# A change to a kernel

A Trainium2 kernel in Tile for eight cores. Each change is traced through the code before it is run; then its result is given, and at the end why.

## The inputs

From the reference program:

~~~python
kernel_name = 'mk_adaln_d1_jaxref_r8_d9799a'
~~~

The reference program's inputs, by name, type and shape, before any split over the cores:

~~~text
L0_attn_x: bfloat16 [8, 512, 128]
L0_attn_Wq: bfloat16 [128, 1024]
L0_attn_Wk: bfloat16 [128, 1024]
L0_attn_Wv: bfloat16 [128, 1024]
L0_attn_Wo: bfloat16 [1024, 128]
L0_attn_rel_emb: bfloat16 [32, 16]
L0_ffn_gate_w: bfloat16 [2, 128]
L0_ffn_w1: bfloat16 [2, 128, 512]
L0_ffn_b1: bfloat16 [2, 512]
L0_ffn_w2: bfloat16 [2, 512, 128]
L0_ffn_b2: bfloat16 [2, 128]
L0_ffn_sw1: bfloat16 [128, 512]
L0_ffn_sb1: bfloat16 [512]
L0_ffn_sw2: bfloat16 [512, 128]
L0_ffn_sb2: bfloat16 [128]
L0_c: bfloat16 [8, 128]
L0_wmod: bfloat16 [128, 768]
~~~

## The kernel

This version passes the check below.

~~~python
import numpy as np
import ml_dtypes
from concourse import mybir
import concourse.bass as bass
from concourse.kernels.custom_comms.mesh import tile_mesh_allgather_device
BF = mybir.dt.bfloat16
HF = mybir.dt.float16
F32 = mybir.dt.float32
AF = mybir.ActivationFunctionType
ALU = mybir.AluOpType
AX = mybir.AxisListType
BUCKET_STARTS = [0, 1, 2, 3, 4, 5, 6, 7, 8, 12, 16, 23, 32, 46, 64, 91]
ALPHA = 3.5
def input_shard_spec():
    b = ("core_a", "core_b", "hbm")
    return {"L0_attn_x": (b, None, None), "L0_c": (b, None)}
def _bucket(d):
    n = -d
    base = 16 if n < 0 else 0
    n = abs(n)
    return base + sum(1 for s in BUCKET_STARTS[1:] if n >= s)
def kernel(tc, ins, outs):
    nc = tc.nc
    x_d, c_d = ins["L0_attn_x"], ins["L0_c"]
    out_d = outs[0]
    groups = [list(range(8))]
    oh = np.zeros((32, 512 + 128), np.float32)
    for i in range(511):
        oh[_bucket(255 - i), i] += 1.0
        oh[15, i] -= 1.0
    oh[31, 512:] += 1.0
    oh[15, 512:] -= 1.0
    oh_d = nc.inline_tensor(oh.astype(ml_dtypes.bfloat16), name="oh_tab")
    eye = np.eye(128, dtype=np.float32)
    id_d = nc.inline_tensor(np.concatenate([eye, eye[::-1]], 1).astype(ml_dtypes.bfloat16), name="id_tab")
    with tc.sbuf_pool(name="const", bufs=1) as cp, tc.sbuf_pool(name="work", bufs=2) as wp, \
            tc.psum_pool(name="ps", bufs=1) as ps:
        def mm(out, lhsT, rhs, start, stop, **kw):
            return nc.tensor.matmul(out, lhsT, rhs, start=start, stop=stop, **kw)
        def misc(shape, dtype=F32):
            return ps.tile(shape, dtype, name="m", tag="m", bufs=2)
        def big(dtype=F32, shape=(128, 1024)):
            return ps.tile(list(shape), dtype, name="S", tag="S", bufs=3)
        x = cp.tile([128, 4, 128], BF, name="x")
        nc.sync.dma_start(out=x[:], in_=x_d[0].rearrange("(b p) d -> p b d", p=128))
        rows = cp.tile([15, 128], BF, name="rows")
        nc.scalar.dma_start(out=rows[14:15, :], in_=c_d[:, :])
        rel = cp.tile([32, 16], BF, name="rel")
        nc.scalar.dma_start(out=rel[:], in_=ins["L0_attn_rel_emb"][:, :])
        idt = cp.tile([128, 256], BF, name="idt")
        nc.sync.dma_start(out=idt[:], in_=id_d[:, :])
        flip = idt[:, 128:256]
        idh = cp.tile([128, 128], HF, name="idh")
        nc.gpsimd.tensor_copy(idh[:], idt[:, 0:128])
        ident = idh[:]
        oht = cp.tile([32, 640], BF, name="oht")
        nc.scalar.dma_start(out=oht[:], in_=oh_d[:, :])
        wmod = cp.tile([128, 6, 128], BF, name="wmod")
        nc.scalar.dma_start(out=wmod[:], in_=ins["L0_wmod"].rearrange("k (s d) -> k s d", s=6))
        wq = cp.tile([128, 1024], BF, name="wq")
        wk = cp.tile([128, 1024], BF, name="wk")
        wv = cp.tile([128, 1024], BF, name="wv")
        nc.sync.dma_start(out=wq[:], in_=ins["L0_attn_Wq"][:, :])
        nc.sync.dma_start(out=wk[:], in_=ins["L0_attn_Wk"][:, :])
        nc.sync.dma_start(out=wv[:], in_=ins["L0_attn_Wv"][:, :])
        nc.scalar.dma_start(out=rows[0:8, :], in_=ins["L0_ffn_b1"].rearrange("e (c p) -> (e c) p", p=128))
        nc.scalar.dma_start(out=rows[8:12, :], in_=ins["L0_ffn_sb1"].rearrange("(c p) -> c p", p=128))
        nc.scalar.dma_start(out=rows[12:14, :], in_=ins["L0_ffn_gate_w"][:, :])
        wo = cp.tile([128, 8, 128], BF, name="wo")
        nc.sync.dma_start(out=wo[:], in_=ins["L0_attn_Wo"].rearrange("(c p) d -> p c d", p=128))
        w1 = cp.tile([128, 3, 512], BF, name="w1")
        nc.sync.dma_start(out=w1[:, 0:2, :], in_=ins["L0_ffn_w1"].rearrange("e d h -> d e h"))
        nc.sync.dma_start(out=w1[:, 2, :], in_=ins["L0_ffn_sw1"][:, :])
        w2 = cp.tile([128, 12, 128], BF, name="w2")
        nc.sync.dma_start(out=w2[:, 0:8, :], in_=ins["L0_ffn_w2"].rearrange("e (c p) d -> p (e c) d", p=128))
        nc.sync.dma_start(out=w2[:, 8:12, :], in_=ins["L0_ffn_sw2"].rearrange("(c p) d -> p c d", p=128))
        b2 = cp.tile([1, 3, 128], BF, name="b2")
        nc.scalar.dma_start(out=b2[:, 0:2, :], in_=ins["L0_ffn_b2"].rearrange("(o e) d -> o e d", o=1))
        nc.scalar.dma_start(out=b2[:, 2, :], in_=ins["L0_ffn_sb2"].rearrange("(o d) -> o d", o=1))
        epsc = cp.tile([128, 1], F32, name="epsc")
        nc.vector.memset(epsc[:], 1e-5)
        ones = cp.tile([128, 128], F32, name="ones")
        nc.gpsimd.memset(ones[:], 1.0)
        onesb = cp.tile([1, 128], BF, name="onesb")
        nc.gpsimd.memset(onesb[:], 1.0)
        v = cp.tile([128, 4, 16, 65], HF, name="v")
        nc.gpsimd.memset(v[:, :, :, 64:65], 1.0)
        warm = cp.tile([128, 1], F32, name="warm")
        nc.scalar.activation(warm[:], epsc[:], AF.Ln)
        def layernorm_stats(src_blocks, n, tag):
            st = wp.tile([128, n, 6], F32, name="st" + tag)
            mv = wp.tile([128, n, 2], F32, name="mv" + tag)
            for i, s in enumerate(src_blocks):
                nc.vector.bn_stats(st[:, i, :], s)
                nc.vector.bn_aggr(mv[:, i, :], st[:, i, :])
            lv = wp.tile([128, n, 1], F32, name="lv" + tag)
            nc.scalar.activation(lv[:], mv[:, :, 1:2], AF.Ln, bias=epsc[:])
            rs = wp.tile([128, n, 1], F32, name="rs" + tag)
            nc.scalar.activation(rs[:], lv[:], AF.Exp, scale=-0.5)
            return mv, rs
        mv, rs = layernorm_stats([x[:, b, :] for b in range(4)], 4, "1")
        xn = cp.tile([128, 4, 128], HF, name="xn")
        for b in range(4):
            nc.vector.tensor_scalar(xn[:, b, :], x[:, b, :], mv[:, b, 0:1], rs[:, b, :], ALU.subtract, ALU.mult)
        rT_p = misc([128, 16], BF)
        nc.tensor.transpose(rT_p[:, 0:15], rows[:], idt[0:15, 0:15])
        rT = cp.tile([128, 15], F32, name="rT")
        nc.vector.tensor_copy(rT[:], rT_p[:, 0:15])
        cc = rT[:, 14:15]
        en = cp.tile([128, 1], F32, name="en")
        cl = cp.tile([128, 1], F32, name="cl")
        nc.vector.tensor_scalar(cl[:], cc, -80.0, None, ALU.max)
        nc.scalar.activation(en[:], cl[:], AF.Exp, scale=-1.0)
        nc.vector.tensor_scalar(en[:], en[:], 1.0, None, ALU.add)
        sg = cp.tile([128, 1], F32, name="sg")
        nc.vector.reciprocal(sg[:], en[:])
        sc = cp.tile([128, 1], F32, name="sc")
        nc.vector.tensor_tensor(sc[:], sg[:], cc, ALU.mult)
        shl = cp.tile([128, 2], BF, name="shl")
        nc.vector.tensor_copy(shl[:, 0:1], sc[:])
        nc.vector.tensor_tensor(shl[:, 1:2], sc[:], shl[:, 0:1], ALU.subtract)
        modc_p = misc([128, 4])
        for j, s in enumerate((0, 1, 3, 4)):
            for t in range(2):
                mm(modc_p[:, j:j + 1], wmod[:, s, :], shl[:, t:t + 1], t == 0, t == 1)
        modc = cp.tile([128, 4], F32, name="modc")
        nc.vector.tensor_copy(modc[:], modc_p[:])
        nc.vector.tensor_scalar(modc[:, 1::2], modc[:, 1::2], 1.0, None, ALU.add)
        sa, ca1, sb, cb1 = (modc[:, j:j + 1] for j in range(4))
        hT_p = misc([128, 512], HF)
        for b in range(4):
            nc.tensor.transpose(hT_p[:, b * 128:(b + 1) * 128], xn[:, b, :], ident)
        hT = cp.tile([128, 512], HF, name="hT")
        nc.vector.tensor_scalar(hT[:], hT_p[:], ca1, sa, ALU.mult, ALU.add)
        sq = cp.tile([128, 2, 8, 32], F32, name="sq")
        nc.scalar.activation(sq[:, 0], wq[:].rearrange("k (p s f) -> k p s f", p=8, f=4)[:, :, :, 0], AF.Square, scale=ca1)
        nc.scalar.activation(sq[:, 1], wk[:].rearrange("k (p s f) -> k p s f", p=8, f=4)[:, :, :, 0], AF.Square, scale=ca1)
        sqr = cp.tile([128, 16], F32, name="sqr")
        nc.vector.tensor_reduce(sqr[:].rearrange("k (a p) -> k a p", a=2), sq[:], AX.X, ALU.add)
        ss_p = misc([128, 16])
        mm(ss_p[:], ones[:], sqr[:], True, True)
        ss = cp.tile([128, 16], F32, name="ss")
        nc.vector.tensor_copy(ss[:], ss_p[:])
        pr = cp.tile([128, 8], F32, name="pr")
        nc.vector.tensor_tensor(pr[:], ss[:, 0:8], ss[:, 8:16], ALU.mult)
        lpr = cp.tile([128, 8], F32, name="lpr")
        tiny = cp.tile([128, 1], F32, name="tiny")
        nc.gpsimd.memset(tiny[:], 1e-30)
        nc.scalar.activation(lpr[:], pr[:], AF.Ln, bias=tiny[:])
        sgm = cp.tile([128, 8], F32, name="sgm")
        nc.scalar.activation(sgm[:], lpr[:], AF.Exp, scale=0.5)
        nshift = cp.tile([128, 8], F32, name="nshift")
        nc.vector.tensor_scalar(nshift[:], sgm[:], -ALPHA * 2.0 / 8.0, None, ALU.mult)
        L_p = misc([16, 512])
        mm(L_p[:, 0:511], rel[:], oht[:, 0:511], True, True)
        L = cp.tile([16, 512], BF, name="L")
        nc.vector.tensor_copy(L[:, 0:511], L_p[:, 0:511])
        L_dram = nc.dram_tensor("L_dram", [16, 512], BF)
        nc.sync.dma_start(out=L_dram[:, 0:511], in_=L[:, 0:511])
        T = [cp.tile([128, 2, 346], BF, name=f"T{p}") for p in range(8)]
        for p in range(8):
            src = bass.AP(L_dram, 2 * p * 512, [[1, 128], [512, 2], [1, 346]])
            eng = nc.sync if p % 2 == 0 else nc.scalar
            eng.dma_start(out=T[p][:], in_=src)
        d_p = misc([128, 16])
        mm(d_p[:], oht[:, 512:640], rel[:], True, True)
        ed = cp.tile([128, 16, 1], F32, name="ed")
        nc.scalar.activation(ed[:, :, 0], d_p[:], AF.Exp)
        QT = [[None, None] for _ in range(8)]
        KT = [None] * 8
        def proj_k(p):
            t = misc([128, 512])
            mm(t[:], wk[:, p * 128:(p + 1) * 128], hT[:], True, True)
            KT[p] = cp.tile([128, 512], HF, name=f"KT{p}")
            nc.vector.tensor_copy(KT[p][:], t[:])
        def proj_q(p, hf):
            t = misc([128, 256])
            mm(t[:], wq[:, p * 128:(p + 1) * 128], hT[:, hf * 256:hf * 256 + 256], True, True)
            QT[p][hf] = cp.tile([128, 256], HF, name=f"QT{p}_{hf}")
            nc.vector.tensor_copy(QT[p][hf][:], t[:])
        def proj_v(b):
            t = big()
            for i in range(2):
                mm(t[:, i * 512:(i + 1) * 512], hT[:, b * 128:(b + 1) * 128], wv[:, i * 512:(i + 1) * 512], True, True)
            (nc.vector.tensor_copy if b % 2 else nc.scalar.copy)(v[:, b, :, 0:64], t[:].rearrange("k (h d) -> k h d", d=64))
        vp = cp.tile([128, 2, 16, 65], HF, name="vp")
        def make_vp():
            for i in range(2):
                nc.gpsimd.tensor_tensor(vp[:, i], v[:, 2 + i], ed[:].to_broadcast([128, 16, 65]), ALU.mult)
        R = cp.tile([128, 2, 8, 4], F32, name="R")
        BAND = [{}, {}]
        for hf in range(2):
            for kb in range(4):
                lo = max(hf * 256, (kb - 1) * 128)
                hi = min(hf * 256 + 256, kb * 128 + 218)
                if hi > lo:
                    BAND[hf][kb] = (lo - hf * 256, lo - kb * 128 + 128, hi - lo)
        ctxn = [cp.tile([128, 2, 1024], HF, name=f"ctxn{h}") for h in range(2)]
        def attn_unit(hf, p, j):
            S = big()
            for i in range(2):
                kb = 2 * j + i
                for h in range(2):
                    r = slice(64 * h, 64 * h + 64)
                    mm(S[:, h * 512 + i * 256:h * 512 + i * 256 + 256], KT[p][r, kb * 128:(kb + 1) * 128], QT[p][hf][r, :],
                       i == 0, False, tile_position=(64 * h, 0), skip_group_check=True)
            for h in range(2):
                for i in range(2):
                    kb = 2 * j + i
                    if kb in BAND[hf]:
                        q0, t0, w = BAND[hf][kb]
                        o = h * 512 + i * 256 + q0
                        mm(S[:, o:o + w], flip, T[p][:, h, t0:t0 + w], False, True, skip_group_check=True)
            P = wp.tile([128, 2, 2, 256], BF, name="P", tag="P", bufs=6)
            nc.scalar.activation(P[:].rearrange("k a b q -> k (a b q)"), S[:], AF.Exp, bias=nshift[:, p:p + 1])
            return P
        def attn_ctx(hf, p, Ps):
            C = misc([128, 4, 65])
            for qb in range(2):
                for h in range(2):
                    for kb in range(4):
                        vt = vp[:, kb - 2] if (kb > 2 * hf + qb + 1) else v[:, kb]
                        mm(C[:, qb * 2 + h, :], Ps[kb // 2][:, h, kb % 2, qb * 128:(qb + 1) * 128], vt[:, 2 * p + h, :],
                           kb == 0, kb == 3)
            nc.vector.reciprocal(R[:, hf, p, :], C[:, :, 64])
            nc.vector.tensor_tensor(
                ctxn[hf][:, :, p * 128:(p + 1) * 128].rearrange("k q (h d) -> k q h d", h=2),
                C[:, :, 0:64].rearrange("k (q h) d -> k q h d", q=2),
                R[:, hf, p, :].rearrange("k (q h o) -> k q h o", q=2, o=1).to_broadcast([128, 2, 2, 64]), ALU.mult)
        def gates_and_scales():
            rep = cp.tile([128, 2, 128], BF, name="rep")
            for t in range(2):
                nc.gpsimd.tensor_copy(rep[:, t, :], shl[:, t:t + 1].to_broadcast([128, 128]))
            g_p = misc([128, 2, 128])
            for s in range(2):
                for t in range(2):
                    mm(g_p[:, s, :], rep[:, t, :], wmod[:, 2 + 3 * s, :], t == 0, t == 1)
            gs = cp.tile([128, 256], F32, name="gs")
            ga = cp.tile([128, 256], F32, name="ga")
            gf = g_p[:].rearrange("k a d -> k (a d)")
            nc.vector.tensor_scalar(gs[:], gf, 0.0, 2.0, ALU.is_ge, ALU.mult)
            nc.vector.scalar_tensor_tensor(ga[:], gs[:], -1.0, gf, ALU.add, ALU.mult)
            nc.vector.tensor_scalar(ga[:], ga[:], 0.25, None, ALU.max)
            nc.vector.scalar_tensor_tensor(ga[:], gs[:], -1.0, ga[:], ALU.add, ALU.mult)
            wos = cp.tile([128, 8, 128], BF, name="wos")
            nc.gpsimd.tensor_tensor(wos[:], wo[:], ga[:, 0:128].unsqueeze(1).to_broadcast([128, 8, 128]), ALU.mult)
            w2s = cp.tile([128, 12, 128], BF, name="w2s")
            nc.gpsimd.tensor_tensor(w2s[:], w2[:], ga[:, 128:256].unsqueeze(1).to_broadcast([128, 12, 128]), ALU.mult)
            bt = cp.tile([1, 128], F32, name="bt")
            nc.gpsimd.tensor_tensor(bt[:], b2[:, 0, :], b2[:, 1, :], ALU.add)
            nc.gpsimd.tensor_tensor(bt[:], bt[:], b2[:, 2, :], ALU.add)
            b2s = cp.tile([1, 128], BF, name="b2s")
            nc.gpsimd.tensor_tensor(b2s[:], bt[:], ga[0:1, 128:256], ALU.mult)
            g0r = cp.tile([128, 2, 128], BF, name="g0r")
            nc.gpsimd.tensor_copy(g0r[:, 0, :], rT[:, 12:13].to_broadcast([128, 128]))
            ng = cp.tile([128, 1], F32, name="ng")
            nc.gpsimd.tensor_scalar(ng[:], rT[:, 13:14], -1.0, None, ALU.mult)
            nc.gpsimd.tensor_copy(g0r[:, 1, :], ng[:].to_broadcast([128, 128]))
            return wos, w2s, b2s, g0r
        def post(hf, wos, w2s, b2s, g0r):
            ctxT = wp.tile([128, 8, 256], HF, name="ctxT", tag="ctxT")
            for g in range(2):
                tp = misc([128, 4, 256], HF)
                for i in range(4):
                    for qb in range(2):
                        nc.tensor.transpose(tp[:, i, qb * 128:(qb + 1) * 128],
                                            ctxn[hf][:, qb, (4 * g + i) * 128:(4 * g + i + 1) * 128], ident)
                nc.vector.tensor_copy(ctxT[:, 4 * g:4 * g + 4, :], tp[:])
            x1 = wp.tile([128, 2, 128], F32, name="x1", tag="x1")
            o_p = misc([128, 2, 128])
            for qb in range(2):
                for p in range(8):
                    mm(o_p[:, qb, :], ctxT[:, p, qb * 128:(qb + 1) * 128], wos[:, p, :], p == 0, p == 7)
            nc.vector.tensor_tensor(x1[:], o_p[:], x[:, 2 * hf:2 * hf + 2, :], ALU.add)
            mv2, rs2 = layernorm_stats([x1[:, qb, :] for qb in range(2)], 2, "2")
            n2 = wp.tile([128, 2, 128], HF, name="n2", tag="n2")
            for qb in range(2):
                nc.vector.tensor_scalar(n2[:, qb, :], x1[:, qb, :], mv2[:, qb, 0:1], rs2[:, qb, :], ALU.subtract, ALU.mult)
            h2_p = misc([128, 256], HF)
            for qb in range(2):
                nc.tensor.transpose(h2_p[:, qb * 128:(qb + 1) * 128], n2[:, qb, :], ident)
            h2 = wp.tile([128, 256], HF, name="h2", tag="h2")
            nc.vector.tensor_scalar(h2[:], h2_p[:], cb1, sb, ALU.mult, ALU.add)
            gd = misc([128, 256])
            for t in range(2):
                mm(gd[:], g0r[:, t, :], h2[:], t == 0, t == 1)
            mk = wp.tile([128, 2, 256], HF, name="mk", tag="mk")
            nc.vector.scalar_tensor_tensor(mk[:, 0, :], gd[:], 0.0, h2[:], ALU.is_ge, ALU.mult)
            nc.vector.tensor_tensor(mk[:, 1, :], h2[:], mk[:, 0, :], ALU.subtract)
            hid = wp.tile([128, 12, 256], BF, name="hid", tag="hid")
            for ci, (e, ch) in enumerate([(2, i) for i in range(4)] + [(0, i) for i in range(4)] + [(1, i) for i in range(4)]):
                rhs = h2[:] if e == 2 else mk[:, e, :]
                hp = misc([128, 256])
                mm(hp[:], w1[:, e, ch * 128:(ch + 1) * 128], rhs, True, True)
                k = 4 * e + ch
                if hf == 1 and ci % 2:
                    nc.scalar.activation(hid[:, k, :], hp[:], AF.Relu, bias=rT[:, k:k + 1])
                else:
                    nc.vector.tensor_scalar(hid[:, k, :], hp[:], rT[:, k:k + 1], 0.0, ALU.add, ALU.max)
            f_p = misc([128, 2, 128])
            for qb in range(2):
                order = [8, 9, 10, 11, 0, 1, 2, 3, 4, 5, 6, 7]
                for n, k in enumerate(order):
                    mm(f_p[:, qb, :], hid[:, k, qb * 128:(qb + 1) * 128], w2s[:, k, :], n == 0, False)
                mm(f_p[:, qb, :], onesb[:], b2s[:], False, True)
            fin = wp.tile([128, 2, 128], BF, name="fin", tag="fin")
            nc.vector.tensor_tensor(fin[:], f_p[:], x1[:], ALU.add)
            return fin
        def send(hf, fin):
            every = wp.tile([128, 8, 256], BF, name="every", tag="every")
            tile_mesh_allgather_device(tc, every[:], fin[:].rearrange("p b d -> p (b d)"), "R p f -> S p R f", replica_groups=groups)
            for b in range(2):
                t0 = hf * 256 + b * 128
                eng = nc.sync if b == 0 else nc.scalar
                eng.dma_start(out=out_d[:, t0:t0 + 128, :].rearrange("r p d -> p r d"), in_=every[:, :, b * 128:(b + 1) * 128])
        proj_k(0)
        proj_q(0, 0)
        for b in range(4):
            proj_v(b)
        make_vp()
        late = None
        for hf in range(2):
            for p in range(8):
                Ps = [attn_unit(hf, p, j) for j in range(2)]
                nh, np_ = (hf, p + 1) if p < 7 else (hf + 1, 0)
                if nh < 2:
                    if nh == 0:
                        proj_k(np_)
                    proj_q(np_, nh)
                if hf == 0 and p == 1:
                    late = gates_and_scales()
                attn_ctx(hf, p, Ps)
                if hf == 1 and p == 1:
                    fin = post(0, *late)
                    send(0, fin)
        fin = post(1, *late)
        send(1, fin)
~~~

## The check

Each version is built for the chip and then run in the instruction-level simulator with its race detector on. The run must end, and the outputs must be finite and agree with the reference within bounds. A version can fail by a data race, a semaphore race, a deadlock, NaN or inf, wrong values, a read of memory that it has not written, or a refusal by the build. The simulator fills memory that was never written with NaN and refuses most reads of bytes that still belong to an earlier tile. Tile gives a tile its slot at its first write; tiles of one tag take their slots in the order in which the code first writes them, while other ready work may be reordered; a deadlock over slots is found when the kernel is built.

## Change 1, to the kernel above

~~~diff
--- before.py
+++ after.py
@@ -24,6 +24,7 @@
     x_d, c_d = ins["L0_attn_x"], ins["L0_c"]
     out_d = outs[0]
     groups = [list(range(8))]
+    E = mybir.EngineType
     oh = np.zeros((32, 512 + 128), np.float32)
     for i in range(511):
         oh[_bucket(255 - i), i] += 1.0
@@ -32,162 +33,154 @@
     oh[15, 512:] -= 1.0
     oh_d = nc.inline_tensor(oh.astype(ml_dtypes.bfloat16), name="oh_tab")
     eye = np.eye(128, dtype=np.float32)
-    id_d = nc.inline_tensor(np.concatenate([eye, eye[::-1]], 1).astype(ml_dtypes.bfloat16), name="id_tab")
+    idh_d = nc.inline_tensor(eye.astype(np.float16), name="idh_tab")
+    idb_d = nc.inline_tensor(np.concatenate([eye[::-1], eye], 1).astype(ml_dtypes.bfloat16), name="idb_tab")
     with tc.sbuf_pool(name="const", bufs=1) as cp, tc.sbuf_pool(name="work", bufs=2) as wp, \
-            tc.psum_pool(name="ps", bufs=1) as ps:
+            tc.psum_pool(name="ps", bufs=1) as ps, tc.manual_schedule(engines={E.PE, E.Activation, E.DVE}):
         def mm(out, lhsT, rhs, start, stop, **kw):
             return nc.tensor.matmul(out, lhsT, rhs, start=start, stop=stop, **kw)
         def misc(shape, dtype=F32):
             return ps.tile(shape, dtype, name="m", tag="m", bufs=2)
-        def big(dtype=F32, shape=(128, 1024)):
+        def big(shape=(128, 1024), dtype=F32):
             return ps.tile(list(shape), dtype, name="S", tag="S", bufs=3)
-        x = cp.tile([128, 4, 128], BF, name="x")
-        nc.sync.dma_start(out=x[:], in_=x_d[0].rearrange("(b p) d -> p b d", p=128))
-        rows = cp.tile([15, 128], BF, name="rows")
-        nc.scalar.dma_start(out=rows[14:15, :], in_=c_d[:, :])
-        rel = cp.tile([32, 16], BF, name="rel")
-        nc.scalar.dma_start(out=rel[:], in_=ins["L0_attn_rel_emb"][:, :])
-        idt = cp.tile([128, 256], BF, name="idt")
-        nc.sync.dma_start(out=idt[:], in_=id_d[:, :])
-        flip = idt[:, 128:256]
-        idh = cp.tile([128, 128], HF, name="idh")
-        nc.gpsimd.tensor_copy(idh[:], idt[:, 0:128])
-        ident = idh[:]
-        oht = cp.tile([32, 640], BF, name="oht")
-        nc.scalar.dma_start(out=oht[:], in_=oh_d[:, :])
-        wmod = cp.tile([128, 6, 128], BF, name="wmod")
-        nc.scalar.dma_start(out=wmod[:], in_=ins["L0_wmod"].rearrange("k (s d) -> k s d", s=6))
-        wq = cp.tile([128, 1024], BF, name="wq")
-        wk = cp.tile([128, 1024], BF, name="wk")
-        wv = cp.tile([128, 1024], BF, name="wv")
-        nc.sync.dma_start(out=wq[:], in_=ins["L0_attn_Wq"][:, :])
-        nc.sync.dma_start(out=wk[:], in_=ins["L0_attn_Wk"][:, :])
-        nc.sync.dma_start(out=wv[:], in_=ins["L0_attn_Wv"][:, :])
-        nc.scalar.dma_start(out=rows[0:8, :], in_=ins["L0_ffn_b1"].rearrange("e (c p) -> (e c) p", p=128))
-        nc.scalar.dma_start(out=rows[8:12, :], in_=ins["L0_ffn_sb1"].rearrange("(c p) -> c p", p=128))
-        nc.scalar.dma_start(out=rows[12:14, :], in_=ins["L0_ffn_gate_w"][:, :])
-        wo = cp.tile([128, 8, 128], BF, name="wo")
-        nc.sync.dma_start(out=wo[:], in_=ins["L0_attn_Wo"].rearrange("(c p) d -> p c d", p=128))
-        w1 = cp.tile([128, 3, 512], BF, name="w1")
-        nc.sync.dma_start(out=w1[:, 0:2, :], in_=ins["L0_ffn_w1"].rearrange("e d h -> d e h"))
-        nc.sync.dma_start(out=w1[:, 2, :], in_=ins["L0_ffn_sw1"][:, :])
-        w2 = cp.tile([128, 12, 128], BF, name="w2")
-        nc.sync.dma_start(out=w2[:, 0:8, :], in_=ins["L0_ffn_w2"].rearrange("e (c p) d -> p (e c) d", p=128))
-        nc.sync.dma_start(out=w2[:, 8:12, :], in_=ins["L0_ffn_sw2"].rearrange("(c p) d -> p c d", p=128))
-        b2 = cp.tile([1, 3, 128], BF, name="b2")
-        nc.scalar.dma_start(out=b2[:, 0:2, :], in_=ins["L0_ffn_b2"].rearrange("(o e) d -> o e d", o=1))
-        nc.scalar.dma_start(out=b2[:, 2, :], in_=ins["L0_ffn_sb2"].rearrange("(o d) -> o d", o=1))
+        wsrc = cp.tile([128, 512], BF, name="wsrc")
+        nc.vector.memset(wsrc[:], 0.0)
         epsc = cp.tile([128, 1], F32, name="epsc")
         nc.vector.memset(epsc[:], 1e-5)
-        ones = cp.tile([128, 128], F32, name="ones")
+        nc.scalar.preload_act_table_set("natural_log_exp_and_others")
+        x = cp.tile([128, 2, 2, 128], BF, name="x")
+        nc.sync.dma_start(out=x[:], in_=x_d[0].rearrange("(h p b) d -> p h b d", p=128, b=2))
+        ccol = cp.tile([128, 1], BF, name="ccol")
+        nc.scalar.dma_start(out=ccol[:], in_=c_d.rearrange("o d -> d o"))
+        idh = cp.tile([128, 128], HF, name="idh")
+        nc.sync.dma_start(out=idh[:], in_=idh_d[:, :])
+        wmod = cp.tile([128, 6, 128], BF, name="wmod")
+        wk = cp.tile([128, 1024], BF, name="wk")
+        wq = cp.tile([128, 1024], BF, name="wq")
+        wv = cp.tile([128, 1024], BF, name="wv")
+        nc.scalar.dma_start(out=wmod[:], in_=ins["L0_wmod"].rearrange("k (s d) -> k s d", s=6))
+        rel = cp.tile([32, 16], BF, name="rel")
+        nc.gpsimd.dma_start(out=rel[:], in_=ins["L0_attn_rel_emb"][:, :])
+        oht = cp.tile([32, 640], BF, name="oht")
+        nc.gpsimd.dma_start(out=oht[:], in_=oh_d[:, :])
+        nc.sync.dma_start(out=wk[:], in_=ins["L0_attn_Wk"][:, :])
+        nc.sync.dma_start(out=wq[:], in_=ins["L0_attn_Wq"][:, :])
+        idb = cp.tile([128, 256], BF, name="idb")
+        nc.sync.dma_start(out=idb[:], in_=idb_d[:, :])
+        flip = idb[:, 0:128]
+        nc.sync.dma_start(out=wv[:], in_=ins["L0_attn_Wv"][:, :])
+        rows = cp.tile([14, 128], BF, name="rows")
+        nc.gpsimd.dma_start(out=rows[0:8, :], in_=ins["L0_ffn_b1"].rearrange("e (c p) -> (e c) p", p=128))
+        nc.gpsimd.dma_start(out=rows[8:12, :], in_=ins["L0_ffn_sb1"].rearrange("(c p) -> c p", p=128))
+        nc.gpsimd.dma_start(out=rows[12:14, :], in_=ins["L0_ffn_gate_w"][:, :])
+        ones = cp.tile([128, 128], BF, name="ones")
         nc.gpsimd.memset(ones[:], 1.0)
-        onesb = cp.tile([1, 128], BF, name="onesb")
-        nc.gpsimd.memset(onesb[:], 1.0)
         v = cp.tile([128, 4, 16, 65], HF, name="v")
         nc.gpsimd.memset(v[:, :, :, 64:65], 1.0)
-        warm = cp.tile([128, 1], F32, name="warm")
-        nc.scalar.activation(warm[:], epsc[:], AF.Ln)
-        def layernorm_stats(src_blocks, n, tag):
+        tiny = cp.tile([128, 1], F32, name="tiny")
+        nc.gpsimd.memset(tiny[:], 1e-30)
+        wps = big()
+        def warm(n):
+            for _ in range(n):
+                mm(wps[:, 0:512], wsrc[:, 0:128], wsrc[:], True, True)
+        warm(5)
+        en = cp.tile([128, 1], F32, name="en")
+        nc.scalar.activation(en[:], ccol[:], AF.Exp, scale=-1.0)
+        def ln_stats(blocks, tag):
+            n = len(blocks)
             st = wp.tile([128, n, 6], F32, name="st" + tag)
             mv = wp.tile([128, n, 2], F32, name="mv" + tag)
-            for i, s in enumerate(src_blocks):
-                nc.vector.bn_stats(st[:, i, :], s)
+            for i, b in enumerate(blocks):
+                nc.vector.bn_stats(st[:, i, :], b)
+            for i, b in enumerate(blocks):
                 nc.vector.bn_aggr(mv[:, i, :], st[:, i, :])
+            return mv
+        def ln_rstd(mv, n, tag):
             lv = wp.tile([128, n, 1], F32, name="lv" + tag)
             nc.scalar.activation(lv[:], mv[:, :, 1:2], AF.Ln, bias=epsc[:])
             rs = wp.tile([128, n, 1], F32, name="rs" + tag)
             nc.scalar.activation(rs[:], lv[:], AF.Exp, scale=-0.5)
-            return mv, rs
-        mv, rs = layernorm_stats([x[:, b, :] for b in range(4)], 4, "1")
-        xn = cp.tile([128, 4, 128], HF, name="xn")
-        for b in range(4):
-            nc.vector.tensor_scalar(xn[:, b, :], x[:, b, :], mv[:, b, 0:1], rs[:, b, :], ALU.subtract, ALU.mult)
-        rT_p = misc([128, 16], BF)
-        nc.tensor.transpose(rT_p[:, 0:15], rows[:], idt[0:15, 0:15])
-        rT = cp.tile([128, 15], F32, name="rT")
-        nc.vector.tensor_copy(rT[:], rT_p[:, 0:15])
-        cc = rT[:, 14:15]
-        en = cp.tile([128, 1], F32, name="en")
-        cl = cp.tile([128, 1], F32, name="cl")
-        nc.vector.tensor_scalar(cl[:], cc, -80.0, None, ALU.max)
-        nc.scalar.activation(en[:], cl[:], AF.Exp, scale=-1.0)
+            return rs
+        mv = ln_stats([x[:, b // 2, b % 2, :] for b in range(4)], "1")
+        rs = ln_rstd(mv, 4, "1")
         nc.vector.tensor_scalar(en[:], en[:], 1.0, None, ALU.add)
         sg = cp.tile([128, 1], F32, name="sg")
         nc.vector.reciprocal(sg[:], en[:])
-        sc = cp.tile([128, 1], F32, name="sc")
-        nc.vector.tensor_tensor(sc[:], sg[:], cc, ALU.mult)
         shl = cp.tile([128, 2], BF, name="shl")
-        nc.vector.tensor_copy(shl[:, 0:1], sc[:])
-        nc.vector.tensor_tensor(shl[:, 1:2], sc[:], shl[:, 0:1], ALU.subtract)
+        nc.vector.tensor_tensor(shl[:, 0:1], sg[:], ccol[:], ALU.mult)
+        nc.vector.scalar_tensor_tensor(shl[:, 1:2], ccol[:], sg[:], shl[:, 0:1], ALU.mult, ALU.subtract)
         modc_p = misc([128, 4])
-        for j, s in enumerate((0, 1, 3, 4)):
+        for j, sl in enumerate((1, 4, 0, 3)):
             for t in range(2):
-                mm(modc_p[:, j:j + 1], wmod[:, s, :], shl[:, t:t + 1], t == 0, t == 1)
+                mm(modc_p[:, j:j + 1], wmod[:, sl, :], shl[:, t:t + 1], t == 0, t == 1)
+        warm(1)
+        xn = cp.tile([128, 4, 128], HF, name="xn")
+        for b in range(4):
+            nc.vector.tensor_scalar(xn[:, b, :], x[:, b // 2, b % 2, :], mv[:, b, 0:1], rs[:, b, :], ALU.subtract, ALU.mult)
         modc = cp.tile([128, 4], F32, name="modc")
-        nc.vector.tensor_copy(modc[:], modc_p[:])
-        nc.vector.tensor_scalar(modc[:, 1::2], modc[:, 1::2], 1.0, None, ALU.add)
-        sa, ca1, sb, cb1 = (modc[:, j:j + 1] for j in range(4))
-        hT_p = misc([128, 512], HF)
-        for b in range(4):
-            nc.tensor.transpose(hT_p[:, b * 128:(b + 1) * 128], xn[:, b, :], ident)
-        hT = cp.tile([128, 512], HF, name="hT")
-        nc.vector.tensor_scalar(hT[:], hT_p[:], ca1, sa, ALU.mult, ALU.add)
-        sq = cp.tile([128, 2, 8, 32], F32, name="sq")
-        nc.scalar.activation(sq[:, 0], wq[:].rearrange("k (p s f) -> k p s f", p=8, f=4)[:, :, :, 0], AF.Square, scale=ca1)
-        nc.scalar.activation(sq[:, 1], wk[:].rearrange("k (p s f) -> k p s f", p=8, f=4)[:, :, :, 0], AF.Square, scale=ca1)
-        sqr = cp.tile([128, 16], F32, name="sqr")
-        nc.vector.tensor_reduce(sqr[:].rearrange("k (a p) -> k a p", a=2), sq[:], AX.X, ALU.add)
-        ss_p = misc([128, 16])
-        mm(ss_p[:], ones[:], sqr[:], True, True)
-        ss = cp.tile([128, 16], F32, name="ss")
-        nc.vector.tensor_copy(ss[:], ss_p[:])
-        pr = cp.tile([128, 8], F32, name="pr")
-        nc.vector.tensor_tensor(pr[:], ss[:, 0:8], ss[:, 8:16], ALU.mult)
-        lpr = cp.tile([128, 8], F32, name="lpr")
-        tiny = cp.tile([128, 1], F32, name="tiny")
-        nc.gpsimd.memset(tiny[:], 1e-30)
-        nc.scalar.activation(lpr[:], pr[:], AF.Ln, bias=tiny[:])
-        sgm = cp.tile([128, 8], F32, name="sgm")
-        nc.scalar.activation(sgm[:], lpr[:], AF.Exp, scale=0.5)
-        nshift = cp.tile([128, 8], F32, name="nshift")
-        nc.vector.tensor_scalar(nshift[:], sgm[:], -ALPHA * 2.0 / 8.0, None, ALU.mult)
+        nc.vector.tensor_scalar(modc[:, 0:2], modc_p[:, 0:2], 1.0, None, ALU.add)
+        nc.vector.tensor_copy(modc[:, 2:4], modc_p[:, 2:4])
+        ca1, cb1, sa, sb = (modc[:, j:j + 1] for j in range(4))
+        sq = cp.tile([128, 2, 8, 8], F32, name="sq")
+        for i, w in enumerate((wk, wq)):
+            nc.scalar.activation(sq[:, i], w[:].rearrange("k (p s f) -> k p s f", p=8, f=16)[:, :, :, 0], AF.Square)
+        sqr = cp.tile([128, 16], BF, name="sqr")
         L_p = misc([16, 512])
         mm(L_p[:, 0:511], rel[:], oht[:, 0:511], True, True)
         L = cp.tile([16, 512], BF, name="L")
-        nc.vector.tensor_copy(L[:, 0:511], L_p[:, 0:511])
-        L_dram = nc.dram_tensor("L_dram", [16, 512], BF)
-        nc.sync.dma_start(out=L_dram[:, 0:511], in_=L[:, 0:511])
+        nc.scalar.copy(L[:, 0:511], L_p[:, 0:511])
         T = [cp.tile([128, 2, 346], BF, name=f"T{p}") for p in range(8)]
-        for p in range(8):
-            src = bass.AP(L_dram, 2 * p * 512, [[1, 128], [512, 2], [1, 346]])
-            eng = nc.sync if p % 2 == 0 else nc.scalar
-            eng.dma_start(out=T[p][:], in_=src)
-        d_p = misc([128, 16])
-        mm(d_p[:], oht[:, 512:640], rel[:], True, True)
-        ed = cp.tile([128, 16, 1], F32, name="ed")
-        nc.scalar.activation(ed[:, :, 0], d_p[:], AF.Exp)
+        def load_T(p, eng):
+            la = L[:]
+            src = bass.AP(la.tensor, la.offset + 2 * p * 512, [[512, 2], [1, 128], [1, 346]])
+            eng.dma_start(out=T[p][:].rearrange("r h j -> h r j"), in_=src)
+        load_T(0, nc.sync)
+        wo = cp.tile([128, 8, 128], BF, name="wo")
+        w1 = cp.tile([128, 3, 512], BF, name="w1")
+        w2 = cp.tile([128, 12, 128], BF, name="w2")
+        b2 = cp.tile([1, 3, 128], BF, name="b2")
+        load_T(1, nc.sync)
+        load_T(2, nc.sync)
+        nc.sync.dma_start(out=wo[:], in_=ins["L0_attn_Wo"].rearrange("(c p) d -> p c d", p=128))
+        for p in range(3, 8):
+            load_T(p, nc.sync)
+        nc.sync.dma_start(out=w1[:, 0:2, :], in_=ins["L0_ffn_w1"].rearrange("e d h -> d e h"))
+        nc.sync.dma_start(out=w1[:, 2, :], in_=ins["L0_ffn_sw1"][:, :])
+        nc.sync.dma_start(out=w2[:, 0:8, :], in_=ins["L0_ffn_w2"].rearrange("e (c p) d -> p (e c) d", p=128))
+        nc.sync.dma_start(out=w2[:, 8:12, :], in_=ins["L0_ffn_sw2"].rearrange("(c p) d -> p c d", p=128))
+        nc.sync.dma_start(out=b2[:, 0:2, :], in_=ins["L0_ffn_b2"].rearrange("(o e) d -> o e d", o=1))
+        nc.sync.dma_start(out=b2[:, 2, :], in_=ins["L0_ffn_sb2"].rearrange("(o d) -> o d", o=1))
+        hT_p = misc([128, 4, 128], HF)
+        for b in range(4):
+            nc.tensor.transpose(hT_p[:, b, :], xn[:, b, :], idh[:])
+        hT = cp.tile([128, 512], HF, name="hT")
+        for h in range(2):
+            nc.vector.tensor_scalar(hT[:, h * 256:(h + 1) * 256].rearrange("k (p b) -> k b p", b=2), hT_p[:, 2 * h:2 * h + 2, :],
+                                    ca1, sa, ALU.mult, ALU.add)
         QT = [[None, None] for _ in range(8)]
         KT = [None] * 8
-        def proj_k(p):
+        def proj_k(p, split=False):
             t = misc([128, 512])
             mm(t[:], wk[:, p * 128:(p + 1) * 128], hT[:], True, True)
             KT[p] = cp.tile([128, 512], HF, name=f"KT{p}")
-            nc.vector.tensor_copy(KT[p][:], t[:])
-        def proj_q(p, hf):
+            if split:
+                nc.vector.tensor_copy(KT[p][:, 0:256], t[:, 0:256])
+                nc.vector.tensor_copy(KT[p][:, 256:512], t[:, 256:512])
+            else:
+                nc.vector.tensor_copy(KT[p][:], t[:])
+        def proj_q(p, hf, copy=None):
             t = misc([128, 256])
             mm(t[:], wq[:, p * 128:(p + 1) * 128], hT[:, hf * 256:hf * 256 + 256], True, True)
             QT[p][hf] = cp.tile([128, 256], HF, name=f"QT{p}_{hf}")
-            nc.vector.tensor_copy(QT[p][hf][:], t[:])
-        def proj_v(b):
-            t = big()
-            for i in range(2):
-                mm(t[:, i * 512:(i + 1) * 512], hT[:, b * 128:(b + 1) * 128], wv[:, i * 512:(i + 1) * 512], True, True)
-            (nc.vector.tensor_copy if b % 2 else nc.scalar.copy)(v[:, b, :, 0:64], t[:].rearrange("k (h d) -> k h d", d=64))
+            (copy or nc.vector.tensor_copy)(QT[p][hf][:], t[:])
+        def proj_v(b, i, copy=None):
+            t = misc([128, 512])
+            mm(t[:], hT[:, b * 128:(b + 1) * 128], wv[:, i * 512:(i + 1) * 512], True, True)
+            (copy or nc.vector.tensor_copy)(v[:, b, i * 8:(i + 1) * 8, 0:64], t[:].rearrange("k (h d) -> k h d", d=64))
+        ed = cp.tile([128, 16, 1], F32, name="ed")
         vp = cp.tile([128, 2, 16, 65], HF, name="vp")
-        def make_vp():
-            for i in range(2):
-                nc.gpsimd.tensor_tensor(vp[:, i], v[:, 2 + i], ed[:].to_broadcast([128, 16, 65]), ALU.mult)
         R = cp.tile([128, 2, 8, 4], F32, name="R")
+        nshift = cp.tile([128, 8], F32, name="nshift")
         BAND = [{}, {}]
         for hf in range(2):
             for kb in range(4):
@@ -196,14 +189,20 @@
                 if hi > lo:
                     BAND[hf][kb] = (lo - hf * 256, lo - kb * 128 + 128, hi - lo)
         ctxn = [cp.tile([128, 2, 1024], HF, name=f"ctxn{h}") for h in range(2)]
-        def attn_unit(hf, p, j):
-            S = big()
+        NS = 16
+        St, Pt = {}, {}
+        def scores(s, j):
+            hf, p = divmod(s, 8)
+            S = St[s, j] = big()
             for i in range(2):
                 kb = 2 * j + i
                 for h in range(2):
                     r = slice(64 * h, 64 * h + 64)
                     mm(S[:, h * 512 + i * 256:h * 512 + i * 256 + 256], KT[p][r, kb * 128:(kb + 1) * 128], QT[p][hf][r, :],
                        i == 0, False, tile_position=(64 * h, 0), skip_group_check=True)
+        def bias(s, j):
+            hf, p = divmod(s, 8)
+            S = St[s, j]
             for h in range(2):
                 for i in range(2):
                     kb = 2 * j + i
@@ -211,11 +210,13 @@
                         q0, t0, w = BAND[hf][kb]
                         o = h * 512 + i * 256 + q0
                         mm(S[:, o:o + w], flip, T[p][:, h, t0:t0 + w], False, True, skip_group_check=True)
-            P = wp.tile([128, 2, 2, 256], BF, name="P", tag="P", bufs=6)
-            nc.scalar.activation(P[:].rearrange("k a b q -> k (a b q)"), S[:], AF.Exp, bias=nshift[:, p:p + 1])
-            return P
-        def attn_ctx(hf, p, Ps):
+        def expo(s, j):
+            P = Pt[s, j] = wp.tile([128, 2, 2, 256], BF, name="P", tag="P", bufs=8)
+            nc.scalar.activation(P[:].rearrange("k a b q -> k (a b q)"), St.pop((s, j))[:], AF.Exp, bias=nshift[:, s % 8:s % 8 + 1])
+        def ctx(s):
+            hf, p = divmod(s, 8)
             C = misc([128, 4, 65])
+            Ps = [Pt.pop((s, 0)), Pt.pop((s, 1))]
             for qb in range(2):
                 for h in range(2):
                     for kb in range(4):
@@ -227,7 +228,12 @@
                 ctxn[hf][:, :, p * 128:(p + 1) * 128].rearrange("k q (h d) -> k q h d", h=2),
                 C[:, :, 0:64].rearrange("k (q h) d -> k q h d", q=2),
                 R[:, hf, p, :].rearrange("k (q h o) -> k q h o", q=2, o=1).to_broadcast([128, 2, 2, 64]), ALU.mult)
-        def gates_and_scales():
+        K = {}
+        def late_consts():
+            rT_p = misc([128, 14], BF)
+            nc.tensor.transpose(rT_p[:], rows[:], idb[0:14, 128:142])
+            rT = K["rT"] = cp.tile([128, 14], F32, name="rT")
+            nc.vector.tensor_copy(rT[:], rT_p[:])
             rep = cp.tile([128, 2, 128], BF, name="rep")
             for t in range(2):
                 nc.gpsimd.tensor_copy(rep[:, t, :], shl[:, t:t + 1].to_broadcast([128, 128]))
@@ -235,103 +241,166 @@
             for s in range(2):
                 for t in range(2):
                     mm(g_p[:, s, :], rep[:, t, :], wmod[:, 2 + 3 * s, :], t == 0, t == 1)
+            graw = cp.tile([128, 256], F32, name="graw")
+            nc.vector.tensor_copy(graw[:], g_p[:].rearrange("k a d -> k (a d)"))
             gs = cp.tile([128, 256], F32, name="gs")
             ga = cp.tile([128, 256], F32, name="ga")
-            gf = g_p[:].rearrange("k a d -> k (a d)")
-            nc.vector.tensor_scalar(gs[:], gf, 0.0, 2.0, ALU.is_ge, ALU.mult)
-            nc.vector.scalar_tensor_tensor(ga[:], gs[:], -1.0, gf, ALU.add, ALU.mult)
-            nc.vector.tensor_scalar(ga[:], ga[:], 0.25, None, ALU.max)
-            nc.vector.scalar_tensor_tensor(ga[:], gs[:], -1.0, ga[:], ALU.add, ALU.mult)
-            wos = cp.tile([128, 8, 128], BF, name="wos")
+            nc.gpsimd.tensor_scalar(gs[:], graw[:], 0.0, 2.0, ALU.is_ge, ALU.mult)
+            nc.gpsimd.tensor_scalar(gs[:], gs[:], -1.0, None, ALU.add)
+            nc.gpsimd.tensor_tensor(ga[:], gs[:], graw[:], ALU.mult)
+            nc.gpsimd.tensor_scalar(ga[:], ga[:], 0.25, None, ALU.max)
+            nc.gpsimd.tensor_tensor(ga[:], ga[:], gs[:], ALU.mult)
+            wos = K["wos"] = cp.tile([128, 8, 128], BF, name="wos")
             nc.gpsimd.tensor_tensor(wos[:], wo[:], ga[:, 0:128].unsqueeze(1).to_broadcast([128, 8, 128]), ALU.mult)
-            w2s = cp.tile([128, 12, 128], BF, name="w2s")
+            w2s = K["w2s"] = cp.tile([128, 12, 128], BF, name="w2s")
             nc.gpsimd.tensor_tensor(w2s[:], w2[:], ga[:, 128:256].unsqueeze(1).to_broadcast([128, 12, 128]), ALU.mult)
             bt = cp.tile([1, 128], F32, name="bt")
             nc.gpsimd.tensor_tensor(bt[:], b2[:, 0, :], b2[:, 1, :], ALU.add)
             nc.gpsimd.tensor_tensor(bt[:], bt[:], b2[:, 2, :], ALU.add)
-            b2s = cp.tile([1, 128], BF, name="b2s")
+            b2s = K["b2s"] = cp.tile([1, 128], BF, name="b2s")
             nc.gpsimd.tensor_tensor(b2s[:], bt[:], ga[0:1, 128:256], ALU.mult)
-            g0r = cp.tile([128, 2, 128], BF, name="g0r")
+            g0r = K["g0r"] = cp.tile([128, 2, 128], BF, name="g0r")
             nc.gpsimd.tensor_copy(g0r[:, 0, :], rT[:, 12:13].to_broadcast([128, 128]))
             ng = cp.tile([128, 1], F32, name="ng")
             nc.gpsimd.tensor_scalar(ng[:], rT[:, 13:14], -1.0, None, ALU.mult)
             nc.gpsimd.tensor_copy(g0r[:, 1, :], ng[:].to_broadcast([128, 128]))
-            return wos, w2s, b2s, g0r
-        def post(hf, wos, w2s, b2s, g0r):
-            ctxT = wp.tile([128, 8, 256], HF, name="ctxT", tag="ctxT")
-            for g in range(2):
-                tp = misc([128, 4, 256], HF)
-                for i in range(4):
-                    for qb in range(2):
-                        nc.tensor.transpose(tp[:, i, qb * 128:(qb + 1) * 128],
-                                            ctxn[hf][:, qb, (4 * g + i) * 128:(4 * g + i + 1) * 128], ident)
-                nc.vector.tensor_copy(ctxT[:, 4 * g:4 * g + 4, :], tp[:])
-            x1 = wp.tile([128, 2, 128], F32, name="x1", tag="x1")
+        ctxT = [cp.tile([128, 8, 256], HF, name=f"ctxT{h}") for h in range(2)]
+        W = [{}, {}]
+        def tr(hf, p0, n, copy=None):
+            tp = misc([128, n, 256], HF)
+            for i in range(n):
+                for qb in range(2):
+                    nc.tensor.transpose(tp[:, i, qb * 128:(qb + 1) * 128],
+                                        ctxn[hf][:, qb, (p0 + i) * 128:(p0 + i + 1) * 128], idh[:])
+            (copy or nc.vector.tensor_copy)(ctxT[hf][:, p0:p0 + n, :], tp[:])
+        def attn_out(hf):
+            w = W[hf]
+            w["x1"] = wp.tile([128, 2, 128], F32, name="x1", tag="x1")
             o_p = misc([128, 2, 128])
-            for qb in range(2):
+            for b in range(2):
                 for p in range(8):
-                    mm(o_p[:, qb, :], ctxT[:, p, qb * 128:(qb + 1) * 128], wos[:, p, :], p == 0, p == 7)
-            nc.vector.tensor_tensor(x1[:], o_p[:], x[:, 2 * hf:2 * hf + 2, :], ALU.add)
-            mv2, rs2 = layernorm_stats([x1[:, qb, :] for qb in range(2)], 2, "2")
+                    mm(o_p[:, b, :], ctxT[hf][:, p, b::2], K["wos"][:, p, :], p == 0, p == 7)
+            nc.vector.tensor_tensor(w["x1"][:], o_p[:], x[:, hf], ALU.add)
+            w["mv"] = ln_stats([w["x1"][:, b, :] for b in range(2)], "2")
+        def ln2_rstd(hf):
+            W[hf]["rs"] = ln_rstd(W[hf]["mv"], 2, "2")
+        def ln2(hf):
+            w = W[hf]
             n2 = wp.tile([128, 2, 128], HF, name="n2", tag="n2")
-            for qb in range(2):
-                nc.vector.tensor_scalar(n2[:, qb, :], x1[:, qb, :], mv2[:, qb, 0:1], rs2[:, qb, :], ALU.subtract, ALU.mult)
+            for b in range(2):
+                nc.vector.tensor_scalar(n2[:, b, :], w["x1"][:, b, :], w["mv"][:, b, 0:1], w["rs"][:, b, :], ALU.subtract, ALU.mult)
             h2_p = misc([128, 256], HF)
-            for qb in range(2):
-                nc.tensor.transpose(h2_p[:, qb * 128:(qb + 1) * 128], n2[:, qb, :], ident)
-            h2 = wp.tile([128, 256], HF, name="h2", tag="h2")
+            for b in range(2):
+                nc.tensor.transpose(h2_p[:, b * 128:(b + 1) * 128], n2[:, b, :], idh[:])
+            h2 = w["h2"] = wp.tile([128, 256], HF, name="h2", tag="h2")
             nc.vector.tensor_scalar(h2[:], h2_p[:], cb1, sb, ALU.mult, ALU.add)
             gd = misc([128, 256])
             for t in range(2):
-                mm(gd[:], g0r[:, t, :], h2[:], t == 0, t == 1)
-            mk = wp.tile([128, 2, 256], HF, name="mk", tag="mk")
+                mm(gd[:], K["g0r"][:, t, :], h2[:], t == 0, t == 1)
+            mk = w["mk"] = wp.tile([128, 2, 256], HF, name="mk", tag="mk")
             nc.vector.scalar_tensor_tensor(mk[:, 0, :], gd[:], 0.0, h2[:], ALU.is_ge, ALU.mult)
             nc.vector.tensor_tensor(mk[:, 1, :], h2[:], mk[:, 0, :], ALU.subtract)
-            hid = wp.tile([128, 12, 256], BF, name="hid", tag="hid")
-            for ci, (e, ch) in enumerate([(2, i) for i in range(4)] + [(0, i) for i in range(4)] + [(1, i) for i in range(4)]):
-                rhs = h2[:] if e == 2 else mk[:, e, :]
-                hp = misc([128, 256])
-                mm(hp[:], w1[:, e, ch * 128:(ch + 1) * 128], rhs, True, True)
-                k = 4 * e + ch
-                if hf == 1 and ci % 2:
-                    nc.scalar.activation(hid[:, k, :], hp[:], AF.Relu, bias=rT[:, k:k + 1])
-                else:
-                    nc.vector.tensor_scalar(hid[:, k, :], hp[:], rT[:, k:k + 1], 0.0, ALU.add, ALU.max)
+            w["hid"] = wp.tile([128, 12, 256], BF, name="hid", tag="hid")
+        def hidden(hf, k, hp, eng):
+            w = W[hf]
+            e, ch = divmod(k, 4)
+            rhs = w["h2"][:] if e == 2 else w["mk"][:, e, :]
+            mm(hp, w1[:, e, ch * 128:(ch + 1) * 128], rhs, True, True)
+            rT = K["rT"]
+            if eng is nc.scalar:
+                nc.scalar.activation(w["hid"][:, k, :], hp, AF.Relu, bias=rT[:, k:k + 1])
+            else:
+                nc.vector.tensor_scalar(w["hid"][:, k, :], hp, rT[:, k:k + 1], 0.0, ALU.add, ALU.max)
+        ORDER = [8, 9, 10, 11, 0, 1, 2, 3, 4, 5, 6, 7]
+        def down(hf):
+            w = W[hf]
             f_p = misc([128, 2, 128])
-            for qb in range(2):
-                order = [8, 9, 10, 11, 0, 1, 2, 3, 4, 5, 6, 7]
-                for n, k in enumerate(order):
-                    mm(f_p[:, qb, :], hid[:, k, qb * 128:(qb + 1) * 128], w2s[:, k, :], n == 0, False)
-                mm(f_p[:, qb, :], onesb[:], b2s[:], False, True)
-            fin = wp.tile([128, 2, 128], BF, name="fin", tag="fin")
-            nc.vector.tensor_tensor(fin[:], f_p[:], x1[:], ALU.add)
-            return fin
-        def send(hf, fin):
+            for b in range(2):
+                for n, k in enumerate(ORDER):
+                    mm(f_p[:, b, :], w["hid"][:, k, b * 128:(b + 1) * 128], K["w2s"][:, k, :], n == 0, False)
+                mm(f_p[:, b, :], ones[0:1, :], K["b2s"][:], False, True)
+            w["fin"] = wp.tile([128, 2, 128], BF, name="fin", tag="fin")
+            nc.vector.tensor_tensor(w["fin"][:], f_p[:], w["x1"][:], ALU.add)
+        def send(hf):
             every = wp.tile([128, 8, 256], BF, name="every", tag="every")
-            tile_mesh_allgather_device(tc, every[:], fin[:].rearrange("p b d -> p (b d)"), "R p f -> S p R f", replica_groups=groups)
-            for b in range(2):
-                t0 = hf * 256 + b * 128
-                eng = nc.sync if b == 0 else nc.scalar
-                eng.dma_start(out=out_d[:, t0:t0 + 128, :].rearrange("r p d -> p r d"), in_=every[:, :, b * 128:(b + 1) * 128])
-        proj_k(0)
-        proj_q(0, 0)
-        for b in range(4):
-            proj_v(b)
-        make_vp()
-        late = None
-        for hf in range(2):
-            for p in range(8):
-                Ps = [attn_unit(hf, p, j) for j in range(2)]
-                nh, np_ = (hf, p + 1) if p < 7 else (hf + 1, 0)
-                if nh < 2:
-                    if nh == 0:
-                        proj_k(np_)
-                    proj_q(np_, nh)
-                if hf == 0 and p == 1:
-                    late = gates_and_scales()
-                attn_ctx(hf, p, Ps)
-                if hf == 1 and p == 1:
-                    fin = post(0, *late)
-                    send(0, fin)
-        fin = post(1, *late)
-        send(1, fin)
+            tile_mesh_allgather_device(tc, every[:], W[hf]["fin"][:].rearrange("p b d -> p (b d)"), "R p f -> S p R f", replica_groups=groups)
+            nc.sync.dma_start(out=out_d[:, hf * 256:(hf + 1) * 256, :].rearrange("r (p b) d -> p r (b d)", b=2), in_=every[:])
+        proj_k(0, split=True)
+        proj_q(0, 0, nc.scalar.copy)
+        nc.vector.tensor_reduce(sqr[:].rearrange("k (a p) -> k a p", a=2), sq[:], AX.X, ALU.add)
+        ss_p = misc([128, 32])
+        mm(ss_p[:, 0:16], ones[:], sqr[:], True, True)
+        mm(ss_p[:, 16:32], oht[:, 512:640], rel[:], True, True)
+        scores(0, 0)
+        lss = cp.tile([128, 16], F32, name="lss")
+        nc.scalar.activation(lss[:], ss_p[:, 0:16], AF.Ln, bias=tiny[:])
+        nc.scalar.activation(ed[:, :, 0], ss_p[:, 16:32], AF.Exp)
+        lsum = cp.tile([128, 8], F32, name="lsum")
+        nc.vector.tensor_tensor(lsum[:], lss[:, 0:8], lss[:, 8:16], ALU.add)
+        sgm = cp.tile([128, 8], F32, name="sgm")
+        nc.scalar.activation(sgm[:], lsum[:], AF.Exp, scale=0.5)
+        nc.vector.tensor_scalar(nshift[:], sgm[:], -ALPHA, None, ALU.mult)
+        bias(0, 0)
+        proj_k(1)
+        proj_q(1, 0, nc.scalar.copy)
+        proj_v(0, 0, nc.scalar.copy)
+        proj_v(0, 1)
+        extras = {
+            5: lambda: tr(0, 0, 4),
+            9: lambda: (tr(0, 4, 4), attn_out(0)),
+            10: lambda: (ln2_rstd(0), ln2(0)),
+            13: lambda: tr(1, 0, 4),
+        }
+        hA = list(ORDER)
+        for s in range(NS):
+            scores(s, 1)
+            if s + 1 < NS:
+                scores(s + 1, 0)
+            bias(s, 1)
+            if s + 1 < NS:
+                bias(s + 1, 0)
+            expo(s, 0)
+            expo(s, 1)
+            if s == 0:
+                proj_k(2)
+                proj_q(2, 0)
+                proj_v(1, 0)
+                proj_v(1, 1)
+                proj_v(2, 0)
+                proj_v(2, 1)
+            if s == 1:
+                proj_v(3, 0)
+                proj_v(3, 1)
+                for i in range(2):
+                    nc.gpsimd.tensor_tensor(vp[:, i], v[:, 2 + i], ed[:].to_broadcast([128, 16, 65]), ALU.mult)
+            if s + 3 < NS:
+                hf, p = divmod(s + 3, 8)
+                if hf == 0:
+                    proj_k(p)
+                proj_q(p, hf)
+            if s >= 2:
+                ctx(s - 2)
+            if s == NS - 1:
+                ctx(s - 1)
+            if s == 3:
+                late_consts()
+            if s in extras:
+                extras[s]()
+            if 11 <= s <= 14:
+                for _ in range(3):
+                    hp = misc([128, 256])
+                    hidden(0, hA.pop(0), hp[:], nc.vector)
+            if s == 15:
+                down(0)
+                send(0)
+        ctx(NS - 1)
+        tr(1, 4, 4)
+        attn_out(1)
+        ln2_rstd(1)
+        ln2(1)
+        for g in range(3):
+            t = big((128, 4, 256))
+            for i in range(4):
+                hidden(1, ORDER[4 * g + i], t[:, i, :], nc.scalar if i % 2 else nc.vector)
+        down(1)
+        send(1)
~~~

### Trace

1. Hunks in diff order.
 - `E = mybir.EngineType` is added. The single id table is split into `idh_d` (fp16) and `idb_d` (bf16, flip then eye).
 - `tc.manual_schedule(engines={PE, Activation, DVE})` fixes code order on those three engines.
 - Loads are reordered. `x` becomes `[128,2,2,128]`, `ccol` is a column, and `rows` shrinks to 14 rows.
 - Warm-up matmuls go into `wps`, tag `S` (3 slots). `ones` becomes bf16.
 - LayerNorm is split. The silu chain drops the clamp. `modc` columns are permuted.
 - `sq` shrinks to `[128,2,8,8]` and `sqr` becomes BF.
 - `L` is no longer sent through DRAM. `load_T` reads SBUF `L` and writes `T[p]` through a rearranged view.
 - `hT` columns are permuted. `proj_v` uses tag `m`.
 - Attention is split into `scores`, `bias`, `expo` and `ctx`; `P` has 8 slots.
 - `late_consts`, `tr`, `attn_out`, `ln2`, `hidden`, `down` and `send` are rewritten, followed by a new pipelined loop.

2. PSUM space. `S` is 1024 fp32, so 4096 bytes or 2 banks, and 3 slots take 6 banks. The largest `m` tiles are `[128,512]` F32 and `[128,4,256]` HF, both 2048 bytes, so 2 slots take 2 banks. The total is 8 of 8. The last `big((128,4,256))` is again 4096 bytes. It fits.

3. Can the fixed order deadlock on `S`? `wps` takes the first slot, `scores(0,0)` the second, `scores(0,1)` the third. `scores(1,0)` waits for `wps`, whose last access is `warm(1)`, far earlier on PE. At s=1, `scores(1,1)` needs the slot of S(0,0), released by `expo(0,0)`, and `scores(2,0)` needs that of S(0,1), released by `expo(0,1)`. Both were issued at s=0 and need only `bias(0,*)` and `nshift`. A middle trip, s=8, has the same distance. At s=15 only `scores(15,1)` is issued. No cycle.

4. Tag `m` before the loop runs modc_p, L_p, hT_p, K0, Q0, ss_p, K1, Q1, V00, V01. hT_p needs modc_p's readers on DVE, which follow the `xn` operations and need nothing from hT_p. K1 needs Q0's ACT copy, issued before `lss`. Q1 needs ss_p, whose readers `lss` and `ed` precede `sgm`. `sgm` waits for DVE `lsum`, which waits only for `lss`. It closes.

5. Are values produced before use in the loop? K/Q for p=1 come before the loop and for p=2 and 3 at s=0; from then on s+3 is made at trip s, while `scores(s+1,0)` reads s+1. `ctx(0)` runs at s=2, after all V blocks and `vp` of s=1. `tr(0,0,4)` at s=5 follows `ctx(3)`; `tr(0,4,4)` at s=9 follows `ctx(7)`; `tr(1,0,4)` at s=13 follows `ctx(11)`. Four trips of three hidden chunks empty the list of 12 before `down(0)`. At s=15 `ctx(13)` and `ctx(14)` run, then `ctx(15)`. Live `P` tiles are those of three trips, 6 against 8 slots. Sound.

6. Is the token permutation consistent? `x[p,h,b]` is token 256h+2p+b. `hT` is written through `"k (p b) -> k b p"`, which restores token order. `attn_out` reads `ctxT[hf][:, p, b::2]`, matching `x[:, hf]`. The store uses `"r (p b) d -> p r (b d)"`. Consistent.

7. Does the shift change the result? Formerly 32 samples per operand had factor ALPHA/4; now 8 samples have factor ALPHA. The square root of a product of two sums is linear in the sample count, so the scale agrees. `ca1` is dropped, but a constant shift cancels in the softmax. The missing clamp matters only for c below about -80.

8. PSUM groups. `modc_p` and `ss_p` run their groups one after another in the bank, so a later `start` clears only the bits of finished groups. In the tail ACT and DVE read two `t[:, i, :]` regions in one bank. The Trainium skill's PSUM page counts same-bank access by two engines as a collision, but the tile dependencies are kept per bank and serialise them. Closed.

9. `load_T` source: `[[512, 2], [1, 128], [1, 346]]` at offset 1024p. `L` has rows of 512, so dim 0 steps one partition (2p, 2p+1). The highest element inside a row is 127+345=472, below 511. Legal and written.

10. `load_T` destination: `T[p][:].rearrange("r h j -> h r j")`. A row of T is 692 elements, so the pattern is `[[346,2],[692,128],[1,346]]`: the leading dim steps half a row and the second steps whole partitions. The Trainium skill's DMA page says that an SBUF-side pattern with a non-leading dim stepping partitions mis-addresses, since the partition is taken from dim 0, and that the plain transposed form is rejected by the compiler. Here dim 0 is not a partition step at all. Nothing printed makes this legal. It could end as a refusal or as unwritten or wrong `T` bytes; a simulator that indexes flat would accept it.

11. `sqr = cp.tile([128, 16], BF)` followed by `nc.vector.tensor_reduce(sqr..., sq[:], AX.X, ALU.add)`. The output of an additive reduction was F32 in the passing code and is now bf16. The check names low-precision accumulation as something the builder refuses, and no line of the diff opens an allowance around this call. The numbers would be harmless (they only feed the shift), but the test is on the dtype. This is met while the kernel is being traced, before any simulation, though after the `load_T` calls are traced.

12. Remaining operands. GpSimd in `late_consts` reads `graw`, an SBUF copy, not `g_p`. `idb[0:14, 128:142]` is the top corner of the eye. `ones[0:1, :]` and `b2s` are both bf16. `preload_act_table_set` names a set holding both exp and ln. These stand.

13. Weighing. The schedule, slots and permutation hold. Two build-time suspects remain, the bf16 additive reduction and the destination whose partition dim is second, and both point first to a refusal. If the builder lets both through, the destination pattern is the riskiest access. The forecast is a refusal by the build, with the bf16 `sqr` as the likelier cause.

Verdict before the run: the build refuses it (chance of passing: 36 in 100).

### Result

The version was refused by the build.

~~~text
ValueError: Not accumulating in float32! This might be a precision bug. Fix or silence `with nc.allow_low_precision(reason=...):`
~~~

## Trying a fix

Step 11 found this fault: "Not accumulating in float32" answers the additive `tensor_reduce` of `sq` into `sqr`, which the change made BF. The repair must reduce into an F32 tile and round afterwards, so `ss_p` still multiplies bf16 `ones` by bf16 `sqr`.

~~~diff
--- before.py
+++ after.py
@@ -126,4 +126,5 @@
             nc.scalar.activation(sq[:, i], w[:].rearrange("k (p s f) -> k p s f", p=8, f=16)[:, :, :, 0], AF.Square)
         sqr = cp.tile([128, 16], BF, name="sqr")
+        sqf = cp.tile([128, 16], F32, name="sqf")
         L_p = misc([16, 512])
         mm(L_p[:, 0:511], rel[:], oht[:, 0:511], True, True)
@@ -328,5 +329,6 @@
         proj_k(0, split=True)
         proj_q(0, 0, nc.scalar.copy)
-        nc.vector.tensor_reduce(sqr[:].rearrange("k (a p) -> k a p", a=2), sq[:], AX.X, ALU.add)
+        nc.vector.tensor_reduce(sqf[:].rearrange("k (a p) -> k a p", a=2), sq[:], AX.X, ALU.add)
+        nc.vector.tensor_copy(sqr[:], sqf[:])
         ss_p = misc([128, 32])
         mm(ss_p[:, 0:16], ones[:], sqr[:], True, True)
~~~

The sum now lands in F32 and one later VectorE copy rounds it, so the message has no cause left. The copy adds 64 bytes per partition and follows the reduction in the fixed VectorE order, before `ss_p` reads it, so no new wait cycle arises. The remaining risk is the `load_T` destination, whose leading dim is not the partition; the first refusal may have hidden it. Chance of passing: 70 in 100.

The patched version was refused by the build.

~~~text
ValueError: I-203: neuron-cc cannot compile the DMA traced at kernel.py:137. Its destination access pattern on T0_195 is [[346, 2], [692, 128], [1, 346]] ([step, count] in elements, after Bass reshaped it to match the other side), starting at element 0. Dim 0 has a step of 346, but dim 0 on SB visits partitions, which are 692 elements apart in this tensor. To stay inside one partition, make that partition dim 0 with a count of 1 and put the steps in later dims, for example tile[p : p + 1, :].rearrange("o (a b) -> o a b", b=...). To visit several partitions, step a multiple of 692 elements, or issue one DMA for each step of dim 0.
~~~

### A second try, on top of the first

The first cause was right and its patch worked; the refusal it hid now shows, the one raised in step 10. `load_T` writes `T[p][:].rearrange("r h j -> h r j")`: 2*346 = 692 elements make a row of T0, so `h` steps 346 in dim 0 and `r` steps 692, one partition, in dim 1. The destination needs `r` in dim 0. The source in SBUF `L` needs `h` there, since its rows of 512 lie in different partitions, and `r` moves by 1 inside one. One pair of matching patterns cannot do both. A source in DRAM has no partition dim, so the passing code's `L_dram` can lead with `[1, 128]`. Splitting per head was passed over. All eight `T` tiles use this helper.

~~~diff
--- before.py
+++ after.py
@@ -131,9 +131,10 @@
         L = cp.tile([16, 512], BF, name="L")
         nc.scalar.copy(L[:, 0:511], L_p[:, 0:511])
+        L_dram = nc.dram_tensor("L_dram", [16, 512], BF)
+        nc.sync.dma_start(out=L_dram[:, 0:511], in_=L[:, 0:511])
         T = [cp.tile([128, 2, 346], BF, name=f"T{p}") for p in range(8)]
         def load_T(p, eng):
-            la = L[:]
-            src = bass.AP(la.tensor, la.offset + 2 * p * 512, [[512, 2], [1, 128], [1, 346]])
-            eng.dma_start(out=T[p][:].rearrange("r h j -> h r j"), in_=src)
+            src = bass.AP(L_dram, 2 * p * 512, [[1, 128], [512, 2], [1, 346]])
+            eng.dma_start(out=T[p][:], in_=src)
         load_T(0, nc.sync)
         wo = cp.tile([128, 8, 128], BF, name="wo")
~~~

The destination becomes the whole tile with partitions in dim 0, and the source is the pattern that the passing version already used. The highest column read is 127 + 345 = 472, inside the 511 written. Tile orders the loads after the store to `L_dram`. No SBUF or PSUM is added. What remains is a third fault behind this one, in the fixed schedule or in the rewritten tail. Chance of passing: 82 in 100.

The patched version passed the check.

The pass confirms the two patches together, not each alone; nothing ran on a chip. Both faults are cured for the check. The patch gives up the direct load from SBUF `L` and restores the trip through `L_dram`. The first cause's "The repair must reduce into an F32 tile" is too strong: the message also names `nc.allow_low_precision`. The second message's other offer, "one DMA for each step of dim 0", was not tried.

## Why change 1 failed

Two rules decide the case, and both come from the messages. An additive reduction whose output is not float32 is refused outside `nc.allow_low_precision`. Before the change, the F32 `sqr` kept this reduction legal.

The second rule concerns a DMA's pattern on an SBUF tensor: as the message puts it, its dim 0 visits partitions, so to visit several it should step a multiple of the tensor's row, and to stay inside one its count should be 1. Before the change, `T[p][:]` led with its partitions, and the source pattern, whose dim 0 steps by 1, read `L_dram`, where no dim is a partition.

On a chip. The build refuses this version, so no program exists and nothing reaches a chip.

The trace in hindsight. The forecast of a refusal was right, and step 11 found the fault that was reported first. One sentence of step 11 is false: the printed check does not name low-precision accumulation; it lists only a refusal by the build in general. The rule itself is real, but its printed source is the message, which came only with the result.

Step 10 was right as well. Its doubt about `T[p][:].rearrange("r h j -> h r j")` was borne out when the first patch let the build go further. All eight `load_T` calls stand before the reduction, yet the reduction was reported first, so this DMA test comes after the calls are traced. Step 13 named both suspects and weighed the likelier one correctly.

The schedule, slot and permutation findings of steps 3 to 6 concern lines that the patched version largely keeps, and its pass agrees with them.

To carry over. When a change narrows the dtype of a tile, look for any additive `tensor_reduce` that writes it: this builder refuses such a reduction into a non-float32 output outside `nc.allow_low_precision`, however harmless the rounding. When a DMA view of an SBUF tile is rearranged, check that dim 0 still steps whole partitions or has a count of 1. One refusal can hide another.
